# Prologue rescheduling: first layer-norm rows 2 and 3 move from ScalarE to GpSimd, and the PE, ScalarE, VectorE and GpSimd prologue sequences are reordered

A Trainium2 kernel in raw Bass, reviewed for correctness before it was run.

## The reference

~~~python
import numpy as np
import jax
import jax.numpy as jnp
def _softmax(x, axis=-1):
    return jax.nn.softmax(x, axis=axis)
def _gelu(x):
    return jax.nn.gelu(x, approximate=True)
def _silu(x):
    return jax.nn.silu(x)
def _sigmoid(x):
    return jax.nn.sigmoid(x)
def _layernorm(x, axis=-1, eps=1e-05):
    m = jnp.mean(x, axis=axis, keepdims=True)
    v = jnp.var(x, axis=axis, keepdims=True)
    return (x - m) / jnp.sqrt(v + eps)
def _scatter_add(tgt, idx, src, axis=0):
    return tgt.at[idx].add(src)
def _segment_sum(src, seg, n):
    return jax.ops.segment_sum(src, seg, n)
kernel_name = 'mk_flamingo_gated_d1_seqx_r4_cdca5e'
def setup_inputs(seed: int=0):
    np.random.seed(seed)
    _w = jnp.asarray
    def _rec_inputs():
        import jax
        import jax.numpy as jnp
        _rk = jax.random.key(seed)
        x = -0.0002928 + 1 * jax.random.normal(jax.random.fold_in(_rk, 1), (2, 512, 512), jnp.float32)
        _lenS = 512 - jax.random.randint(jax.random.fold_in(_rk, 7), (2,), 0, max(1, 512 // 4) + 1, jnp.int32)
        _lenS2 = 1024 - jax.random.randint(jax.random.fold_in(_rk, 8), (2,), 0, max(1, 1024 // 4) + 1, jnp.int32)
        _ctx_512P = jax.random.normal(jax.random.fold_in(_rk, 11), (2, 16, 128), jnp.float32)
        _ctx_512c = jax.random.dirichlet(jax.random.fold_in(_rk, 511), 0.3 * jnp.ones((16,), jnp.float32), (2, 1024))
        _ctx_512t = jnp.einsum('bsk,bkd->bsd', _ctx_512c, _ctx_512P)
        _ctx_512t = _ctx_512t * jax.lax.rsqrt(jnp.mean(jnp.square(_ctx_512t)) + 1e-12) * 0.953939
        ctx_512 = 0.000227908 + 0.99994 * (_ctx_512t + 0.3 * jax.random.normal(jax.random.fold_in(_rk, 611), (2, 1024, 128), jnp.float32))
        _g = jax.random.normal(jax.random.fold_in(_rk, 9001), (2, 1), jnp.float32)
        _g = jnp.sign(_g) * jnp.maximum(jnp.abs(_g), 1.0) + (_g == 0) * 1.0
        g_xattn = _g[0]
        g_ffn = _g[1]
        return (x, ctx_512, g_xattn, g_ffn)
    x, ctx_512, g_xattn, g_ffn = _rec_inputs()
    def _L0_xattn_setup():
        import jax, jax.numpy as jnp
        import numpy as np
        B, S, L = (2, 256, 256)
        DIM_Q, H, K, D_C, D_CQ, R = (512, 16, 128, 128, 384, 64)
        def _rope_tables(seq_len, dim, dtype):
            inv_freq = 1.0 / 10000.0 ** (jnp.arange(0, dim, 2, dtype=dtype) / dim)
            t = jnp.arange(seq_len, dtype=dtype)
            freqs = t[:, None] * inv_freq[None, :]
            sin = jnp.repeat(jnp.sin(freqs), 2, axis=-1)
            cos = jnp.repeat(jnp.cos(freqs), 2, axis=-1)
            return (sin, cos)
        def _rotate_half(x):
            h = x.shape[-1] // 2
            return jnp.concatenate([-x[..., h:], x[..., :h]], axis=-1)
        key = jax.random.key(seed)
        ks = jax.random.split(key, 8)
        s_in = 1.0 / np.sqrt(DIM_Q)
        s_k = 1.0 / np.sqrt(K)
        s_cq = 1.0 / np.sqrt(D_CQ)
        s_c = 1.0 / np.sqrt(D_C)
        return {'hidden_q': jax.random.normal(ks[0], (B, S, DIM_Q), jnp.float32), 'kv_c': jax.random.normal(ks[1], (B, L, D_C), jnp.float32), 'Wq': jax.random.normal(ks[2], (H * K, DIM_Q), jnp.float32) * s_in, 'w_kc_q': jax.random.normal(ks[3], (H, K, D_CQ), jnp.float32) * s_k, 'w_kc_kv': jax.random.normal(ks[4], (H, K, D_C), jnp.float32) * s_k, 'W_qr': jax.random.normal(ks[5], (H, D_CQ, R), jnp.float32) * s_cq / np.sqrt(R), 'W_kr': jax.random.normal(ks[6], (H, D_C, R), jnp.float32) * s_c, 'Wo': jax.random.normal(ks[7], (DIM_Q, H * K), jnp.float32) * s_k}
    _L0_xattn_all = _L0_xattn_setup()
    _L0_xattn_in = {k: v for k, v in _L0_xattn_all.items() if k in ('Wq', 'w_kc_q', 'w_kc_kv', 'W_qr', 'W_kr', 'Wo')}
    del _L0_xattn_all
    def _L0_ffn_setup():
        import jax, jax.numpy as jnp
        import numpy as np
        EPS = 1e-08
        def _rmsnorm(x, g):
            return g * (x * jax.lax.rsqrt(jnp.mean(x * x, axis=-1, keepdims=True) + EPS))
        def _act_quant(x):
            scale = 127.0 / jnp.clip(jnp.max(jnp.abs(x), axis=-1, keepdims=True), 0.0001, None)
            y = jnp.clip(jnp.round(x * scale), -128, 127) / scale
            return x + jax.lax.stop_gradient(y - x)
        def _ternary_quant(w):
            s = jnp.mean(jnp.abs(w))
            wq = jnp.round(jnp.tanh(w / (s + EPS))) * jnp.arctanh(s)
            return w + jax.lax.stop_gradient(wq - w)
        def _linear_bit(x, w, g):
            xq = _act_quant(_rmsnorm(x, g))
            wq = _ternary_quant(w)
            return jnp.einsum('bsd,od->bso', xq, wq)
        key = jax.random.key(seed)
        k = jax.random.split(key, 4)
        B, S, D, H = (4, 512, 512, 2048)
        std_up = float(np.sqrt(2.0 / (D + H)))
        std_dn = float(np.sqrt(2.0 / (H + D)))
        return {'x': jax.random.normal(k[0], (B, S, D), dtype=jnp.float32), 'w1': jax.random.normal(k[1], (H, D), dtype=jnp.float32) * std_up, 'g1': jnp.ones((D,), dtype=jnp.float32), 'w2': jax.random.normal(k[2], (H, D), dtype=jnp.float32) * std_up, 'g2': jnp.ones((D,), dtype=jnp.float32), 'w3': jax.random.normal(k[3], (D, H), dtype=jnp.float32) * std_dn, 'g3': jnp.ones((H,), dtype=jnp.float32)}
    _L0_ffn_all = _L0_ffn_setup()
    _L0_ffn_in = {k: v for k, v in _L0_ffn_all.items() if k in ('w1', 'g1', 'w2', 'g2', 'w3', 'g3')}
    del _L0_ffn_all
    return {'x': x, 'ctx_512': ctx_512, 'g_xattn': g_xattn, 'g_ffn': g_ffn, 'L0_xattn_Wq': _L0_xattn_in['Wq'], 'L0_xattn_w_kc_q': _L0_xattn_in['w_kc_q'], 'L0_xattn_w_kc_kv': _L0_xattn_in['w_kc_kv'], 'L0_xattn_W_qr': _L0_xattn_in['W_qr'], 'L0_xattn_W_kr': _L0_xattn_in['W_kr'], 'L0_xattn_Wo': _L0_xattn_in['Wo'], 'L0_ffn_w1': _L0_ffn_in['w1'], 'L0_ffn_g1': _L0_ffn_in['g1'], 'L0_ffn_w2': _L0_ffn_in['w2'], 'L0_ffn_g2': _L0_ffn_in['g2'], 'L0_ffn_w3': _L0_ffn_in['w3'], 'L0_ffn_g3': _L0_ffn_in['g3']}
def reference(x, ctx_512, g_xattn, g_ffn, L0_xattn_Wq, L0_xattn_w_kc_q, L0_xattn_w_kc_kv, L0_xattn_W_qr, L0_xattn_W_kr, L0_xattn_Wo, L0_ffn_w1, L0_ffn_g1, L0_ffn_w2, L0_ffn_g2, L0_ffn_w3, L0_ffn_g3):
    import jax
    import jax.numpy as jnp
    def _L0_xattn_ref(hidden_q, kv_c, Wq, w_kc_q, w_kc_kv, W_qr, W_kr, Wo):
        import jax, jax.numpy as jnp
        import numpy as np
        B, S, L = (2, 256, 256)
        DIM_Q, H, K, D_C, D_CQ, R = (512, 16, 128, 128, 384, 64)
        def _rope_tables(seq_len, dim, dtype):
            inv_freq = 1.0 / 10000.0 ** (jnp.arange(0, dim, 2, dtype=dtype) / dim)
            t = jnp.arange(seq_len, dtype=dtype)
            freqs = t[:, None] * inv_freq[None, :]
            sin = jnp.repeat(jnp.sin(freqs), 2, axis=-1)
            cos = jnp.repeat(jnp.cos(freqs), 2, axis=-1)
            return (sin, cos)
        def _rotate_half(x):
            h = x.shape[-1] // 2
            return jnp.concatenate([-x[..., h:], x[..., :h]], axis=-1)
        b, s, _ = hidden_q.shape
        l = kv_c.shape[1]
        q_hk = (hidden_q @ Wq.T).reshape(b, s, H, K)
        q_big = jnp.einsum('bshk,hkq->bshq', q_hk, w_kc_q)
        sin, cos = _rope_tables(l, D_C, kv_c.dtype)
        kv_rope = kv_c * cos[None] + _rotate_half(kv_c) * sin[None]
        q_r = jnp.einsum('bshq,hqr->bhsr', q_big, W_qr)
        k_r = jnp.einsum('bld,hdr->bhlr', kv_rope, W_kr)
        scores = jnp.einsum('bhsr,bhlr->bhsl', q_r, k_r)
        attn = jax.nn.softmax(scores, axis=-1)
        ctx_c = jnp.einsum('bhsl,bld->bhsd', attn, kv_rope)
        ctx_lat = jnp.einsum('bhsd,hkd->bshk', ctx_c, w_kc_kv)
        out = ctx_lat.reshape(b, s, H * K) @ Wo.T
        return out
    def _L0_ffn_ref(x, w1, g1, w2, g2, w3, g3):
        import jax, jax.numpy as jnp
        import numpy as np
        EPS = 1e-08
        def _rmsnorm(x, g):
            return g * (x * jax.lax.rsqrt(jnp.mean(x * x, axis=-1, keepdims=True) + EPS))
        def _act_quant(x):
            scale = 127.0 / jnp.clip(jnp.max(jnp.abs(x), axis=-1, keepdims=True), 0.0001, None)
            y = jnp.clip(jnp.round(x * scale), -128, 127) / scale
            return x + jax.lax.stop_gradient(y - x)
        def _ternary_quant(w):
            s = jnp.mean(jnp.abs(w))
            wq = jnp.round(jnp.tanh(w / (s + EPS))) * jnp.arctanh(s)
            return w + jax.lax.stop_gradient(wq - w)
        def _linear_bit(x, w, g):
            xq = _act_quant(_rmsnorm(x, g))
            wq = _ternary_quant(w)
            return jnp.einsum('bsd,od->bso', xq, wq)
        swish = jax.nn.silu(_linear_bit(x, w1, g1))
        x_v = _linear_bit(x, w2, g2)
        h = swish * x_v
        return _linear_bit(h, w3, g3)
    x = x + jnp.tanh(g_xattn[0]) * _L0_xattn_ref(_layernorm(x, axis=-1), ctx_512, L0_xattn_Wq, L0_xattn_w_kc_q, L0_xattn_w_kc_kv, L0_xattn_W_qr, L0_xattn_W_kr, L0_xattn_Wo)
    x = x + jnp.tanh(g_ffn[0]) * _L0_ffn_ref(_layernorm(x, axis=-1), L0_ffn_w1, L0_ffn_g1, L0_ffn_w2, L0_ffn_g2, L0_ffn_w3, L0_ffn_g3)
    return x
_drawn_inputs = setup_inputs
def setup_inputs(seed=0):
    import zlib
    import numpy as np
    out = dict(_drawn_inputs(seed))
    spreads = {'L0_ffn_g1': (1.0, 0.2), 'L0_ffn_g2': (1.0, 0.2), 'L0_ffn_g3': (1.0, 0.2)}
    factors = {}
    for name, (base, spread) in spreads.items():
        noise = np.random.default_rng([zlib.crc32(name.encode()), seed]).standard_normal(out[name].shape)
        drawn = base * np.exp(spread * noise) if base else spread * noise
        out[name] = jnp.asarray(drawn.astype(out[name].dtype))
    for name, factor in factors.items():
        out[name] = (out[name] * factor).astype(out[name].dtype)
    return out
~~~

## The kernel before

This version passed the check below.

Parts that the change does not touch are left out, as marked.

~~~python
from contextlib import ExitStack
import numpy as np
import concourse.bass as bass
from concourse import mybir
ALU = mybir.AluOpType
ACT = mybir.ActivationFunctionType
F32 = mybir.dt.float32
F32R = mybir.dt.float32r
BF16 = mybir.dt.bfloat16
FP8 = mybir.dt.float8e4
I32 = mybir.dt.int32
I16 = mybir.dt.int16
AX_X = mybir.AxisListType.X
P = 128
BATCH, SEQ, DIM = 2, 512, 512
LCTX, DC = 1024, 128
HEADS, HK, DCQ, R = 16, 128, 384, 64
FF = 2048
TOK = BATCH * SEQ
TT = TOK // P
ST = SEQ // P
LT = LCTX // P
DT = DIM // P
QT = DCQ // P
PAIRS = HEADS // 2
UNITS = 2 * HEADS
NF = 512
WPARTS = 4
WHALF = FF // 2
LN_EPS = 1e-05
RMS_EPS = 1e-08
QMAX = 127.0
MAGIC = 1.5 * 2.0 ** 23
HEADS_AT_ONCE = 2
SCORE_STEP = {3: (1, 1), 7: (2, 0)}
MAX_FIRST = {0: 0}
MAX_STEP = {0: 1, 3: 2, 4: 3}
EXP_STEP = {0: 0, 1: 1, 4: 2, 5: 3}
INV_STEP = {1: 0, 2: 1, 5: 2, 6: 3}
PV_STEP = [[(1, 6)], [(1, 7)], [], [(0, 0)], [(0, 1)], [(0, 2), (0, 3)], [(0, 4)], [(0, 5)]]
ET_RING = 4
CTX_STEP = 2
SUM_STEPS = {0: (5, 7), 1: (5,), 2: (5, 7), 3: (6,)}
TANH_STEPS = {w: (2, 6) for w in range(4)}
ROUND_STEPS = {w: (5, 7) for w in range(4)}
SUM_HALVES, QUANT_HALVES, SUM_PAIRS = 6, 8, 4
SIDE = [
# ... lines 48 to 52 left out
WK_AT = (1, 1)
# ... lines 54 to 60 left out
PROLOGUE_TASKS = [("m",), ("a",), ("k", 0, 0), ("k", 0, 1), ("q", 0, 0), ("q", 0, 1), ("q", 1), ("k", 1, 0), ("k", 1, 1)]
CTX_BANK = 3
PRO_BANK = (0, 1, CTX_BANK, 0, 2, 0, CTX_BANK, 0, CTX_BANK)
PRO_INDEX = {t: i for i, t in enumerate(PROLOGUE_TASKS)}
# ... lines 65 to 73 left out
ORDER = {"first": orders(True, False), "mid": orders(False, False), "last": orders(False, True)}
BATCH0, BATCH1 = ([("q", b), ("k", b, 0), ("k", b, 1)] for b in range(BATCH))
SIDE_PER_PAIR = len(ORDER["mid"])
SIDE_BASE = len(PROLOGUE_TASKS) - 2
HI_KINDS = ("q", "k", "b")
HI_ORDER = {v: {t: i for i, t in enumerate([t for t in o if t[0] in HI_KINDS])} for v, o in ORDER.items()}
HI_PER_PAIR = len(HI_ORDER["mid"])
HI_BASE = sum(t[0] in HI_KINDS for t in PROLOGUE_TASKS)
# ... lines 82 to 85 left out
BANKS = 3
PLACES = 51
# ... lines 88 to 96 left out
USERS = {v: bank_users(v == "first", v == "last") for v in ("first", "mid", "last")}
PLACE0 = {"first": PLACES - 1 - len(USERS["first"]), "mid": 0, "last": 0}
PLACE = {v: {u: PLACE0[v] + i for i, u in enumerate(us)} for v, us in USERS.items()}
# ... lines 100 to 111 left out
def build(nc, A):
    with ExitStack() as ctx:
        def sb(name, shape, dt=F32):
            return ctx.enter_context(nc.sbuf_tensor(name, shape, dt))
        def pst(name, shape, dt=F32):
            return ctx.enter_context(nc.psum_tensor(name, shape, dt))
        def sem(name):
            return ctx.enter_context(nc.semaphore(name))
# ... lines 120 to 123 left out
        E = sb("E", [P, 2, ST, LCTX])
# ... lines 125 to 127 left out
        W_INV = 54
# ... lines 129 to 148 left out
        def sa(name, shape, dt=F32):
            return att.enter_context(nc.sbuf_tensor(name, shape, dt))
# ... lines 151 to 209 left out
        XT_BANK = (ps_s4[:, 0, :], ps_s4[:, 1, :], ps_b[:, 1, :], ps_b[:, 2, :], ps_ctx[:, :], ps_b[:, 1, :], ps_b[:, 2, :], ps_b[:, 0, :])
        KVT_BANK = (ps_s4[:, 2, :], ps_s4[:, 3, :], ps_b[:, 1, :], ps_b[:, 2, :])
        xn = E[:, 1, :, :].rearrange("p a b -> p (a b)").rearrange("p (t d) -> p t d", d=DIM)
        early = wq8[:, :, :].rearrange("p a b -> p (a b)").bitcast(F32)
        kv_raw = early[:, 0:BATCH * LCTX].rearrange("p (b l d) -> p b l d", b=BATCH, d=DC)
        rot = early[:, BATCH * LCTX:2 * BATCH * LCTX].rearrange("p (b l d) -> p b l d", b=BATCH, d=DC)
        trig = w_stage[:, 0, 0:LT * DC].rearrange("p (c l d) -> p c l d", c=2, d=DC // 2)
        ld_x = [sem("ld_x" + str(i)) for i in range(TT // 2)]
        ld_ctx, ld_trig, ld_wq = [sem("ld_ctx0"), sem("ld_ctx1")], sem("ld_trig"), sem("ld_wq")
        ld_const, ld_gate = sem("ld_const"), sem("ld_gate")
        ld_qw, ld_kr, ld_bw, ld_g, ld_g3 = (sem(n) for n in ("ld_qw", "ld_kr", "ld_bw", "ld_g", "ld_g3"))
        ld_w = [sem("ld_w0"), sem("ld_w1")]
        dve_pro, pow_done, xnt_psum, xnt_copied = (sem(n) for n in ("dve_pro", "pow_done", "xnt_psum", "xnt_copied"))
        xn_dve, xn_act, xn_pool = (sem(n) for n in ("xn_dve", "xn_act", "xn_pool"))
        kv0_front, kv0_back, kv1_ready = (sem(n) for n in ("kv0_front", "kv0_back", "kv1_ready"))
        ln_var, ln_bias, rope_pool, kvlo_ready = (sem(n) for n in ("ln_var", "ln_bias", "rope_pool", "kvlo_ready"))
        kvhi_ready, kvt_psum, kvthi_ready, kvt_ready = (
            sem(n) for n in ("kvhi_ready", "kvt_psum", "kvthi_ready", "kvt_ready"))
        gate_ready, mz_zeroed = sem("gate_ready"), sem("mz_zeroed")
        side_done, side_hi, side_freed = sem("side_done"), sem("side_hi"), sem("side_freed")
        wkhi_ready, wk_ready = sem("wkhi_ready"), sem("wk_ready")
        scores_done, max_done, exp_done, inv_done, scaled = (
            sem(n) for n in ("scores_done", "max_done", "exp_done", "inv_done", "scaled"))
        et_done, ethi_done, et_split, pv_done, ctxhi_done, ctx_done = (
            sem(n) for n in ("et_done", "ethi_done", "et_split", "pv_done", "ctxhi_done", "ctx_done"))
        pool_passed, pe_passed, dve_passed, act_passed = (sem(n) for n in ("pool_passed", "pe_passed", "dve_passed", "act_passed"))
        w_taken, w_total, mean_chain, w_tanh_ready, w_tern_ready = (
            sem(n) for n in ("w_taken", "w_total", "mean_chain", "w_tanh_ready", "w_tern_ready"))
        x_dram = A["x"].rearrange("(t p) d -> p t d", p=P)
        out_dram = A["out"].rearrange("(t p) d -> p t d", p=P)
# ... lines 240 to 242 left out
        LAST_SIDE = SIDE_PER_PAIR * 7 + SIDE_BASE + len(ORDER["last"])
        def rope_parts(eng, b, ls):
# ... lines 245 to 247 left out
            def table(c, lo, hi):
                n = (hi - lo) // 2
                return trig[:, c, ls, lo // 2:hi // 2].rearrange("p l (i o) -> p l i o", o=1)\
                    .broadcast_to([P, ls.stop - ls.start, n, 2])
            return (lambda: eng.tensor_tensor(pairs(rot, 0, half), pairs(kv_raw, half, DC), table(1, 0, half), ALU.mult),
                    lambda: eng.tensor_tensor(pairs(rot, half, DC), pairs(kv_raw, 0, half), table(1, half, DC), ALU.mult),
                    lambda: eng.tensor_tensor(pairs(kv_raw, 0, DC), pairs(kv_raw, 0, DC), table(0, 0, DC), ALU.mult),
                    lambda: eng.tensor_tensor(kv_raw[:, b, ls, :], kv_raw[:, b, ls, :], rot[:, b, ls, :], ALU.add))
        FRONT, BACK, WHOLE = slice(0, LT // 2), slice(LT // 2, LT), slice(0, LT)
        def is0(p):
# ... lines 258 to 262 left out
        y_ready, yg_ready, yam_ready, yms_ready, yrms_ready, yfac_chain, q12_ready, ydeq_ready = (
            sem(n) for n in ("y_ready", "yg_ready", "yam_ready", "yms_ready", "yrms_ready",
                             "yfac_chain", "q12_ready", "ydeq_ready"))
        t12_done, q12T_ready, gate_done, up_done, sil_done, h_done, hg_done, ham_ready = (
            sem(n) for n in ("t12_done", "q12T_ready", "gate_done", "up_done", "sil_done", "h_done", "hg_done",
                             "ham_ready"))
        hms_ready, hms_scaled, hrms_ready, hfac_chain, q3_ready, t3_done, et_free = (
            sem(n) for n in ("hms_ready", "hms_scaled", "hrms_ready", "hfac_chain", "q3_ready",
                             "t3_done", "et_free"))
        hdeq_ready = sem("hdeq_ready")
        mm3_done, side_read, stored, ffn_chain, atanh_dve, atanh_act, ln2_var, ln2_done, ln2_bias = (
            sem(n) for n in ("mm3_done", "side_read", "stored", "ffn_chain", "atanh_dve", "atanh_act", "ln2_var",
                             "ln2_done", "ln2_bias"))
        HC = FF // NF
        HCH = 4
# ... lines 278 to 288 left out
        STATS_AT = {(1, 7): 0, (2, 7): 1, (3, 7): 2}
        NEGBIAS_AT = {(2, 1): 0, (3, 2): 1}
        NORM_AT = {(2, 2): (-2, 0), (2, 3): (-1, 1), (3, 4): (0, 0), (3, 6): (1, 1)}
        ROWMAX_AT = {(2, 4): (-2, 0), (2, 6): (-1, 1)}
        ROWQUANT_AT = {(2, 5): (-2, 0), (2, 7): (-1, 1)}
        ATANH_DVE_AT = {(0, 1): 0, (0, 5): 1, (1, 5): 2}
        ATANH_ACT_AT = {(0, 2): 0, (0, 6): 1}
        ROWDEQ_AT = {(2, 6): (-2, 0), (3, 0): (-1, 1)}
        TURN_AT = {(3, 0): (-1, 1), (3, 2): (0, 0)}
        TURNED_AT = {(3, 0): (-1, 1), (3, 2): (0, 0)}
        GATE_UP_AT = {(3, 1): 0, (3, 3): 1, (3, 5): 2, (3, 7): 3}
        SILU_AT = {(3, 2): 0, (3, 4): 1, (3, 6): 2}
        PRODUCT_AT = {(3, 2): 0, (3, 4): 1, (3, 6): 2}
        HMAX_AT = {(3, 4): 0, (3, 6): 1}
# ... lines 303 to 307 left out
        def ffn_sp(sp):
# ... lines 309 to 313 left out
            with sp.Fori(0, TT) as t:
                sp.wait_ge(side_read, t + (SIDE_READ0 + 1))
                sp.dma_start(out_dram[:, bass.ds(t, 1), :], x_sb[:, bass.ds(t, 1), :]).then_inc(stored, 16)
            sp.wait_ge(stored, 16 * TT)
        def ln2_root(pool, i):
            cols = LN2_GROUPS[i]
            pool.wait_ge(ln2_var, i + 1)
            nc.gpsimd.tensor_tensor(ln2_rstd[:, cols], ln2_eps[:, cols], minus_half[:, cols], ALU.pow).then_inc(ln2_done, 1)
        def rms_root(pool, i):
            cols = LN2_GROUPS[i]
            pool.wait_ge(yms_ready, i + 1)
            nc.gpsimd.tensor_tensor(y_rms[:, cols], y_ms[:, cols], minus_half[:, cols], ALU.pow).then_inc(yrms_ready, cols.stop - cols.start)
        def normed(pool, t, k):
            if not (isinstance(t, int) and t < 0):
                pool.wait_ge(q12_ready, t + 1)
            pool.wait_ge(y_ready, t + 3)
            for i in range(2):
                nc.gpsimd.tensor_tensor(yg[:, k, i, :], y_f[:, k, :], g12[:, i, :], ALU.mult).then_inc(yg_ready, 1)
        def gain(pool, t, k, c):
            cols = slice(c * NF, (c + 1) * NF)
            if c == 0 and not (isinstance(t, int) and t < 2):
                pool.wait_ge(q3_ready, t - 1)
            pool.wait_ge(h_done, 4 * t + (c + 1))
            nc.gpsimd.tensor_tensor(hg[:, k, cols], h_f[:, k, cols], g3[:, cols], ALU.mult).then_inc(hg_done, 1)
        def hidden_root(pool, t, k):
            ms = h_ms[:, k:k + 1]
            pool.wait_ge(hms_ready, t + 1)
            pool.sem_inc(pool_passed, 1)
            nc.gpsimd.tensor_scalar(ms, ms, 1.0 / FF, RMS_EPS, ALU.mult, ALU.add).then_inc(hms_scaled, 1)
            pool.wait_ge(hms_scaled, t + 1)
            nc.gpsimd.tensor_tensor(h_rms[:, k:k + 1], ms, minus_half[:, 0:1], ALU.pow).then_inc(hrms_ready, 1)
        def ffn_pool_early(pool, t):
            if t == 1:
# ... lines 347 to 397 left out
        def ffn_pe_early(pe, w, c):
            if (w, c) in TURN_AT:
                if TURN_AT[w, c][0] < 0:
                    pe.wait_ge(exp_done, ST * UNITS)
                turn_rows(pe, *TURN_AT[w, c])
            if (w, c) in GATE_UP_AT:
# ... lines 404 to 441 left out
        def norm_act(act, t, k):
# ... lines 443 to 445 left out
            nc.scalar.activation(y_f[:, k, :], x_tile(t + 2), ACT.Identity, bias=small[:, bass.ds(t + 218, 1)],
                                 scale=small[:, bass.ds(t + 210, 1)]).then_inc(y_ready, 1)
        def silu(act, t, k, c):
            if c == 0:
                act.wait_ge(ydeq_ready, t + 1)
            act.wait_ge(gate_done, 4 * t + (c + 1))
            nc.scalar.activation(sil[:, c % 2, :], ps_s4[:, c % 2, :], ACT.Silu,
                                 scale=y_deq[:, 2 * k:2 * k + 1]).then_inc(sil_done, 1)
        def turned_rows(act, t, k):
            act.wait_ge(t12_done, t + 2)
# ... lines 456 to 470 left out
        def ffn_act(act):
            t3 = ps_et.rearrange("p a b -> p (a b)").bitcast(I16).rearrange("p (a c) -> p a c", a=2)
            def step(t, k, mm=False, norm=False, turn=False, quant=False, out=False):
# ... lines 474 to 484 left out
                if quant:
                    if not (isinstance(t, int) and t < 3):
                        act.wait_ge(t3_done, 2 * t - 4)
                    act.wait_ge(hfac_chain, HCH * t)
                    nc.scalar.activation(qn3[:, 1 - k, :], hg[:, 1 - k, :], ACT.Copy, scale=h_fac[:, 1 - k:2 - k]).then_inc(q3_ready, 1)
                if mm:
                    hidden_square(act, t, k)
# ... lines 492 to 498 left out
        def ln2_stats(dve, i):
# ... lines 500 to 510 left out
            cols = LN2_GROUPS[i]
            nc.vector.tensor_scalar(ln2_eps[:, cols], ln2_mv[:, cols, 1], LN_EPS, None, ALU.add).then_inc(ln2_var, 1)
        def ln2_negbias(dve, i):
            cols = LN2_GROUPS[i]
# ... lines 515 to 518 left out
            link(dve, nc.vector.tensor_tensor(y_ms[:, cols], y_ms[:, cols], ln2_mv[:, cols, 1], ALU.mult))
            nc.vector.tensor_scalar(y_ms[:, cols], y_ms[:, cols], RMS_EPS, None, ALU.add).then_inc(yms_ready, 1)
        def atanh_part(dve, i):
            one_m, arg = f_scr[:, 9:12], f_scr[:, 0:3]
            if i == 0:
                nc.vector.tensor_scalar(one_m, w_mean, -1.0, 1.0, ALU.mult, ALU.add).then_inc(atanh_dve, 1)
                dve.wait_ge(atanh_dve, 1)
                nc.vector.reciprocal(f_scr[:, 12:15], one_m).then_inc(atanh_dve, 1)
                dve.wait_ge(atanh_dve, 2)
                nc.vector.tensor_scalar(f_scr[:, 15:18], w_mean, 1.0, None, ALU.add).then_inc(atanh_dve, 1)
                dve.wait_ge(atanh_dve, 3)
                nc.vector.tensor_tensor(arg, f_scr[:, 15:18], f_scr[:, 12:15], ALU.mult).then_inc(atanh_dve, 1)
            elif i == 1:
                dve.wait_ge(atanh_act, 1)
                nc.vector.tensor_scalar(f_atanh, f_scr[:, 3:6], 0.5, None, ALU.mult).then_inc(atanh_dve, 1)
                link(dve, nc.vector.tensor_tensor(f_scr[:, 15:18], f_scr[:, 15:18], one_m, ALU.mult))
                link(dve, nc.vector.reciprocal(f_scr[:, 12:15], f_scr[:, 15:18]))
# ... lines 536 to 576 left out
        def product(dve, t, k, c):
# ... lines 578 to 583 left out
            nc.vector.scalar_tensor_tensor(h_f[:, k, cols], ps_s4[:, 2 + c % 2, :], y_deq[:, 2 * k + 1:2 * k + 2],
                                           sil[:, c % 2, :], ALU.mult, ALU.mult).then_inc(h_done, 1)
        def chunk_max(dve, t, k, c):
            dve.wait_ge(hg_done, 4 * t + (c + 1))
# ... lines 588 to 609 left out
        def ffn_dve(dve):
            def hidden_scale(t, n):
# ... lines 612 to 616 left out
                if not (isinstance(t, int) and t < 2):
                    dve.wait_ge(side_read, t + (SIDE_READ0 - 2))
                nc.vector.tensor_tensor(h_deq[:, n:n + 1], h_am[:, n:n + 1], f_w127[:, 2:3], ALU.mult).then_inc(hdeq_ready, 1)
            def step(t, k, mm=False, norm=False, turn=False, quant=False, out=False):
                if isinstance(t, int) and t == 1:
# ... lines 622 to 659 left out
                if out:
                    dve.wait_ge(mm3_done, t - 1)
                    dve.wait_ge(hdeq_ready, t - 1)
                    x = x_tile(t - 2)
                    nc.vector.scalar_tensor_tensor(x, ps_side, h_deq[:, k:k + 1], x, ALU.mult, ALU.add).then_inc(side_read, 1)
            product(dve, 0, 0, 3)
            norm_max(dve, 0, 0)
# ... lines 667 to 681 left out
        def sp_pair(sp, p, variant, mode):
# ... lines 683 to 694 left out
            if is0(p):
                for ready in (kv0_front, kv0_back, kv1_ready):
                    sp.wait_ge(ready, 1)
            for g in range(SUM_HALVES if mode == "sum" else QUANT_HALVES):
                if not (is0(p) and g < 2):
# ... lines 700 to 705 left out
        def _(sp):
            def load_x(i):
                sp.dma_start(x_sb[:, 2 * i:2 * i + 2, :], x_dram[:, 2 * i:2 * i + 2, :]).then_inc(ld_x[i], 16)
            load_x(0)
            sp.dma_start(trig, trig_dram).then_inc(ld_trig, 16)
# ... lines 711 to 720 left out
            ffn_sp(sp)
        def pool_scale(pool, p, w, t):
            e = E[:, w % 2, t, :]
            k = (w % 2) * ST + t
            pool.wait_ge(inv_done, 16 * p + (4 * w + t + 1))
            pool.sem_inc(pool_passed, 1)
            nc.gpsimd.tensor_scalar(e, e, rowinv[:, k:k + 1], 1.0, ALU.mult, ALU.mult).then_inc(scaled, 1)
        def pool_unit(pool, p, w, last=False):
            for t in range(ST):
                pool_scale(pool, p, w, t)
                if last:
                    ffn_pool_early(pool, t)
        def pool_pair(pool, p, last=False):
            for w in range(4 - last):
                if last and w == 2:
                    ln2_root(pool, 0)
                pool_unit(pool, *next_unit(p, w), last=last and w == 2)
        @block.gpsimd
        def _(pool):
            pool.dma_start(g_raw[:, 0:1], A["g_x"].partition_broadcast(P)).then_inc(ld_gate, 16)
            pool.dma_start(g_raw[:, 1:2], A["g_f"].partition_broadcast(P)).then_inc(ld_gate, 16)
            def root(i):
                cols = LN1_GROUPS[i]
                pool.wait_ge(ln_var, i + 1)
                nc.gpsimd.tensor_tensor(ln_rstd[:, cols], ln_eps[:, cols], minus_half[:, cols], ALU.pow).then_inc(pow_done, 1)
            def normed_row(t):
                pool.wait_ge(pow_done, 3)
                nc.gpsimd.tensor_scalar(xn[:, t, :], x_sb[:, t, :], ln_mv[:, t, 0:1], ln_rstd[:, t:t + 1],
                                        ALU.subtract, ALU.mult).then_inc(xn_pool, 1)
            root(0)
            pool.wait_ge(ld_ctx[0], 16)
            pool.wait_ge(ld_trig, 16)
            turn_a, turn_b, scale, add = rope_parts(nc.gpsimd, 0, BACK)
            turn_a()
            turn_b().then_inc(rope_pool, 1)
            pool.wait_ge(rope_pool, 1)
            scale().then_inc(rope_pool, 1)
            pool.wait_ge(rope_pool, 2)
            add().then_inc(kv0_back, 1)
            root(1)
            pool.wait_ge(ld_ctx[1], 16)
            turn_a, turn_b, scale, add = rope_parts(nc.gpsimd, 1, WHOLE)
            turn_a()
            turn_b().then_inc(rope_pool, 1)
            root(2)
            normed_row(6)
            normed_row(7)
            pool_scale(pool, 0, 0, 0)
            pool.wait_ge(rope_pool, 3)
            scale().then_inc(rope_pool, 1)
            pool_scale(pool, 0, 0, 1)
            pool.wait_ge(rope_pool, 4)
            add().then_inc(kv1_ready, 1)
            pool_scale(pool, 0, 0, 2)
            pool_scale(pool, 0, 0, 3)
            pool_pair(pool, 0)
            with pool.Fori(1, 7) as p:
                pool_pair(pool, p)
            pool_pair(pool, 7, last=True)
            ffn_pool(pool)
        def out_matmuls(into, u, s):
            for h in range(2):
                cols = slice((2 * s + h) * P, (2 * s + h + 1) * P)
                nc.tensor.matmul(into, ctx_hi[:, u % 2, cols], b_hi[:, h, :], start=(h == 0), stop=False)
                nc.tensor.matmul(into, ctx_lo[:, u % 2, cols], b_hi[:, h, :], start=False, stop=False)
                last = nc.tensor.matmul(into, ctx_hi[:, u % 2, cols], b_lo[:, h, :], start=False, stop=(h == 1))
            return last
# ... lines 788 to 791 left out
        def side_matmuls(pe, p, variant, task, into, at=None):
# ... lines 793 to 841 left out
            last.then_inc(side_done, 1)
        def score_matmuls(pe, p, w, s):
            if not (is0(p) and w == 0 and s == 0):
                pe.wait_ge(exp_done, 16 * p + (4 * w + 2 * s))
# ... lines 846 to 883 left out
        def pe_pair(pe, p, variant, mean=False):
            for w in range(4):
                tasks = side_tasks(w, variant == "first", variant == "last")
                for c in range(LT):
# ... lines 888 to 894 left out
                    into = ps_b[:, bank_of(variant, ("turn", w, c)), :]
                    for s in range(ST):
                        last = nc.tensor.transpose(into[:, s * P:(s + 1) * P],
                                                   E[:, w % 2, s, c * P:(c + 1) * P], ident[:, :])
                    last.then_inc(et_done, 1)
                    ahead, half = SCORE_STEP.get(c, (4, 0))
                    if w + ahead < (4 if variant == "last" else 6) and ahead < 4:
                        if (w + ahead, half) == (2, 0) and not is0(p):
                            pe.wait_ge(side_freed, side_index(p, "mid", max(BATCH1, key=ORDER["mid"].get)) + (1 - SIDE_PER_PAIR))
                        elif (w + ahead, half) == (4, 0):
                            pe.wait_ge(side_freed, side_index(p, variant, max(BATCH0, key=ORDER[variant].get)) + 1)
                        score_matmuls(pe, *unit_ahead(p, w, ahead), half)
                    for back, tile in PV_STEP[c]:
                        if not (variant == "first" and w < back):
# ... lines 909 to 919 left out
            out_matmuls(ps_b[:, s % 3, :], 3, s).then_inc(side_done, 1)
        @block.tensor
        def _(pe):
            def task(i):
                side_matmuls(pe, 0, "first", PROLOGUE_TASKS[i], prologue_bank(i), at=i)
            def turn_kv(g, into):
                b, half = divmod(g, 2)
                pe.wait_ge(kv1_ready if b else (kv0_front, kv0_back)[half], 1)
                for l in range(4):
                    last = nc.tensor.transpose(into[:, l * P:(l + 1) * P], kv_raw[:, b, 4 * half + l, :], ident[:, :])
                last.then_inc(kvt_psum, 1)
            def turn_x(t, into):
                ready, count = {0: (xn_dve, 1), 1: (xn_dve, 2), 2: (xn_act, 1), 3: (xn_act, 2),
                                4: (xn_dve, 3), 5: (xn_dve, 4), 6: (xn_pool, 1), 7: (xn_pool, 2)}[t]
                pe.wait_ge(ready, count)
                for c in range(DT):
                    last = nc.tensor.transpose(into[:, c * P:(c + 1) * P], xn[:, t, c * P:(c + 1) * P], ident[:, :])
                last.then_inc(xnt_psum, 1)
            pe.wait_ge(ld_const, 16)
            task(0)
            turn_x(0, XT_BANK[0])
            turn_x(1, XT_BANK[1])
            turn_kv(0, KVT_BANK[0])
            turn_kv(1, KVT_BANK[1])
            task(1)
            task(2)
            task(3)
            task(4)
            pe.wait_ge(side_freed, 5)
            score_matmuls(pe, 0, 0, 0)
            turn_x(2, XT_BANK[2])
            turn_x(3, XT_BANK[3])
            task(5)
            turn_x(4, XT_BANK[4])
            pe.wait_ge(xnt_copied, 4)
            turn_x(5, XT_BANK[5])
            turn_x(6, XT_BANK[6])
            pe.wait_ge(side_freed, 6)
            turn_x(7, XT_BANK[7])
            score_matmuls(pe, 0, 0, 1)
            task(6)
            turn_kv(2, KVT_BANK[2])
            turn_kv(3, KVT_BANK[3])
            score_matmuls(pe, 0, 1, 0)
            task(7)
            pe.wait_ge(side_freed, 7)
            task(8)
            pe_pair(pe, 0, "first")
            with pe.Fori(1, 4) as p:
                pe_pair(pe, p, "mid")
            mean_matmul(pe)
            with pe.Fori(4, 7) as p:
                pe_pair(pe, p, "mid", mean=True)
            pe_pair(pe, 7, "last")
            for back, tile in PV_STEP[0] + PV_STEP[1]:
                pv_matmuls(pe, 7, 3, tile)
# ... lines 976 to 978 left out
        def side_high(act, p, variant, task, bank_in, at=None):
# ... lines 980 to 991 left out
            last.then_inc(side_hi, 1)
        def kv_high(act, b):
            if b == 0:
                act.wait_ge(kv0_front, 1)
# ... lines 996 to 998 left out
            copy_act(kv_hi[:, b, :, :], kv_raw[:, b, :, :]).then_inc(kvhi_ready, 1)
        def wk_high(act, ready):
            act.wait_ge(ld_kr, ready)
            copy_act(wk_hi[:, :, :], wkr_s[:, :, :]).then_inc(wkhi_ready, 1)
        def exp_tile(act, p, w, t):
            act.wait_ge(max_done, 16 * p + (4 * w + t + 1))
            k = (w % 2) * ST + t
            nc.scalar.activation(E[:, w % 2, t, :], ps_s[:, t % 2, :], ACT.Exp, bias=negmax[:, k:k + 1],
                                 accum_out=rowsum[:, k:k + 1]).then_inc(exp_done, 1)
        def ctx_high(act, p, w):
# ... lines 1009 to 1018 left out
        def tanh_half(act, p, g):
# ... lines 1020 to 1023 left out
            act.sem_inc(act_passed, 1)
            nc.scalar.activation(w_stage[:, half, :], w_stage[:, half, :], ACT.Tanh, scale=small[:, bass.ds(p + (W_INV - SUM_PAIRS), 1)])\
                .then_inc(w_tanh_ready, 1)
        def act_pair(act, p, variant, mode):
            g = 0
            for w in range(4):
                for c in range(LT):
# ... lines 1031 to 1043 left out
                    if (w, c) == KV1_AT and variant == "first":
                        kv_high(act, 1)
                    if c in SUM_STEPS[w] and mode == "sum":
                        sum_half(act, p, g)
# ... lines 1048 to 1054 left out
        def _(act):
            act.dma_start(ident[:, :], A["ident"]).then_inc(ld_const, 16)
            act.dma_start(kv_raw[:, 0, :, :], ctx_dram[:, 0, :, :]).then_inc(ld_ctx[0], 16)
            load_q(act, 0)
            load_kr(act, 0)
            load_wq(act, 0)
            def task(i):
                side_high(act, 0, "first", PROLOGUE_TASKS[i], prologue_bank(i), at=i)
            def kvt_high(g):
                b, half = divmod(g, 2)
                act.wait_ge(kvt_psum, g + 1)
                copy_act(kvT_hi[:, b, half * NF:(half + 1) * NF], KVT_BANK[g]).then_inc(kvthi_ready, 1)
            def xnt_copy(t):
                act.wait_ge(xnt_psum, t + 1)
                copy_act(xnT[:, :, t * P:(t + 1) * P], XT_BANK[t].rearrange("p (c s) -> p c s", c=DT)).then_inc(xnt_copied, 1)
            def normed_row(t):
                nc.scalar.activation(xn[:, t, :], x_sb[:, t, :], ACT.Identity, bias=ln_nbias[:, t:t + 1],
                                     scale=ln_rstd[:, t:t + 1]).then_inc(xn_act, 1)
            wk_high(act, 16)
            xnt_copy(0)
            xnt_copy(1)
            kvt_high(0)
            kvt_high(1)
            act.wait_ge(ln_bias, 1)
            normed_row(2)
            normed_row(3)
            for i in (2, 3, 4):
                task(i)
            xnt_copy(2)
            xnt_copy(3)
            exp_tile(act, 0, 0, 0)
            exp_tile(act, 0, 0, 1)
            task(5)
            for t in range(4, TT):
                xnt_copy(t)
            kv_high(act, 0)
            exp_tile(act, 0, 0, 2)
            exp_tile(act, 0, 0, 3)
            task(6)
            kvt_high(2)
            kvt_high(3)
            task(7)
            task(8)
            act.wait_ge(ld_gate, 32)
            nc.scalar.activation(g_tanh, g_raw, ACT.Tanh).then_inc(gate_ready, 1)
            act_pair(act, 0, "first", "sum")
            with act.Fori(1, 4) as p:
                act_pair(act, p, "mid", "sum")
            with act.Fori(4, 7) as p:
                act_pair(act, p, "mid", "quant")
            act_pair(act, 7, "last", None)
            silu(act, 0, 0, 3)
            ctx_high(act, 7, 3)
            ffn_act(act)
        def lo_part(out, full, hi):
            return nc.vector.tensor_tensor(out, full, hi.bitcast(F32), ALU.subtract)
        def side_low(dve, p, variant, task, bank_in, at=None, hi_at=None):
            kind = task[0]
# ... lines 1113 to 1130 left out
            else:
                x = x_sb[:, 2 * task[1] + task[2], :]
                last = nc.vector.scalar_tensor_tensor(x, bank_in, g_tanh[:, 0:1], x, ALU.mult, ALU.add)
            last.then_inc(side_freed, 1)
        def kv_low(dve, b):
            dve.wait_ge(kvhi_ready, b + 1)
            lo_part(kv_lo[:, b, :, :], kv_raw[:, b, :, :], kv_hi[:, b, :, :]).then_inc(kvlo_ready, 1)
        def wk_low(dve, ready):
            dve.wait_ge(wkhi_ready, ready)
            lo_part(wk_lo[:, :, :], wkr_s[:, :, :], wk_hi[:, :, :]).then_inc(wk_ready, 1)
        def max_tile(dve, p, w, t):
            dve.wait_ge(scores_done, 16 * p + (4 * w + t + 1))
            k = (w % 2) * ST + t
            nc.vector.tensor_reduce(negmax[:, k:k + 1], ps_s[:, t % 2, :], AX_X, ALU.max, negate=True).then_inc(max_done, 1)
        def inv_tile(dve, p, w, t):
            dve.wait_ge(exp_done, 16 * p + (4 * w + t + 1))
            k = (w % 2) * ST + t
            nc.vector.reciprocal(rowinv[:, k:k + 1], rowsum[:, k:k + 1]).then_inc(inv_done, 1)
        def ctx_low(dve, p, w):
# ... lines 1150 to 1152 left out
        def round_half(dve, p, g):
# ... lines 1154 to 1157 left out
            dve.sem_inc(dve_passed, 1)
            nc.vector.tensor_scalar(w_tern[:, :], w_stage[:, half, :], MAGIC, MAGIC, ALU.add, ALU.subtract, saturate=False)\
                .then_inc(w_tern_ready, 1)
            dve.wait_ge(w_tern_ready, rounded + (g + 1))
            at = p * (WPARTS * FF // 4) + (j * FF // 4 + half * WHALF // 4 - SUM_PAIRS * WPARTS * FF // 4)
            nc.vector.tensor_copy(wq8_words[:, bass.ds(at, WHALF // 4)], w_tern[:, :].bitcast(I32)).then_inc(w_taken, 1)
        def dve_pair(dve, p, variant, mode):
            g = 0
            for w in range(4):
                scores = not (variant == "last" and w == 3)
                for c in range(LT):
# ... lines 1169 to 1187 left out
                    if (w, c) == KV1_AT and variant == "first":
                        kv_low(dve, 1)
                    if quant:
                        round_half(dve, p, g)
# ... lines 1192 to 1195 left out
        def _(dve):
            count = [0]
            def link(ins):
                count[0] += 1
                ins.then_inc(dve_pro, 1)
                dve.wait_ge(dve_pro, count[0])
            nc.vector.memset(mz[:, :, :], 0.0).then_inc(mz_zeroed, 1)
            nc.vector.memset(minus_half, -0.5)
            def stats(i):
                cols = LN1_GROUPS[i]
                for t in range(TT)[cols]:
                    if t % 2 == 0:
                        dve.wait_ge(ld_x[t // 2], 16)
                    last = nc.vector.bn_stats(ln_st[:, t, :], x_sb[:, t, :])
                link(last)
                for t in range(TT)[cols]:
                    last = nc.vector.bn_aggr(ln_mv[:, t, :], ln_st[:, t, :])
                link(last)
                nc.vector.tensor_scalar(ln_eps[:, cols], ln_mv[:, cols, 1], LN_EPS, None, ALU.add).then_inc(ln_var, 1)
            def normed_row(t):
                nc.vector.tensor_scalar(xn[:, t, :], x_sb[:, t, :], ln_mv[:, t, 0:1], ln_rstd[:, t:t + 1],
                                        ALU.subtract, ALU.mult).then_inc(xn_dve, 1)
            def task(i):
                side_low(dve, 0, "first", PROLOGUE_TASKS[i], prologue_bank(i), at=i, hi_at=i - 2)
            def kvt_low(g):
                b, hf = divmod(g, 2)
                cols = slice(hf * NF, (hf + 1) * NF)
                dve.wait_ge(kvthi_ready, g + 1)
                lo_part(kvT_lo[:, b, cols], KVT_BANK[g], kvT_hi[:, b, cols]).then_inc(kvt_ready, 1)
            stats(0)
            dve.wait_ge(pow_done, 1)
            normed_row(0)
            normed_row(1)
            task(0)
            dve.wait_ge(ld_ctx[0], 16)
            dve.wait_ge(ld_trig, 16)
            turn_a, turn_b, scale, add = rope_parts(nc.vector, 0, FRONT)
            turn_a()
            link(turn_b())
            link(scale())
            add().then_inc(kv0_front, 1)
            stats(1)
            wk_low(dve, 1)
            kvt_low(0)
            kvt_low(1)
            task(1)
            dve.wait_ge(pow_done, 2)
            cols = LN1_GROUPS[1]
            nc.vector.scalar_tensor_tensor(ln_nbias[:, cols], ln_mv[:, cols, 0], -1.0, ln_rstd[:, cols], ALU.mult, ALU.mult)\
                .then_inc(ln_bias, 1)
            task(2)
            task(3)
            task(4)
            stats(2)
            max_tile(dve, 0, 0, 0)
            max_tile(dve, 0, 0, 1)
            dve.wait_ge(pow_done, 3)
            normed_row(4)
            inv_tile(dve, 0, 0, 0)
            normed_row(5)
            inv_tile(dve, 0, 0, 1)
            task(5)
            kv_low(dve, 0)
            max_tile(dve, 0, 0, 2)
            max_tile(dve, 0, 0, 3)
            inv_tile(dve, 0, 0, 2)
            task(6)
            inv_tile(dve, 0, 0, 3)
            kvt_low(2)
            kvt_low(3)
            task(7)
            task(8)
            dve.wait_ge(gate_ready, 1)
            dve_pair(dve, 0, "first", "sum")
            with dve.Fori(1, 4) as p:
                dve_pair(dve, p, "mid", "sum")
            dve.wait_ge(w_total, 1)
            nc.vector.tensor_reduce(w_mean, mean_psum.rearrange("p (j c) -> p j c", j=3), AX_X, ALU.add).then_inc(mean_chain, 1)
            dve.wait_ge(mean_chain, 1)
            nc.vector.tensor_scalar(w_mean, w_mean, -2.0 / (DIM * FF), None, ALU.mult).then_inc(mean_chain, 1)
            dve.wait_ge(mean_chain, 2)
            nc.vector.tensor_scalar(w_eps, w_mean, RMS_EPS, None, ALU.add).then_inc(mean_chain, 1)
            dve.wait_ge(mean_chain, 3)
            nc.vector.reciprocal(w_inv, w_eps).then_inc(mean_chain, 1)
# ... lines 1280 to 1290 left out
def kernel(**inputs):
# ... lines 1292 to 1313 left out
    aps = {k[3:]: nc.dram_tensor(k, v.shape, mybir.dt.from_np(v.dtype), kind="ExternalInput").ap() for k, v in arrays.items()}
    aps["out"] = nc.dram_tensor("out", (TOK, DIM), F32, kind="ExternalOutput").ap()
# ... lines 1316 to 1319 left out
~~~

## The change

The change shortens the prologue before the attention pairs begin. GpSimd takes over normalising token tiles 2 and 3, using a multiply-add form (`ln_rstd`, `ln_nbias`) for all its rows, and VectorE produces the negative bias for both later groups in a `negbias` helper. ScalarE is relieved of those rows. The second half of the first score unit, the batch-1 context transposes and the batch-0 rope are issued earlier, while the high/low split of the batch-0 context moves later, closer to its use.

~~~diff
--- before.py
+++ after.py
@@ -219,9 +219,9 @@
         ld_const, ld_gate = sem("ld_const"), sem("ld_gate")
         ld_qw, ld_kr, ld_bw, ld_g, ld_g3 = (sem(n) for n in ("ld_qw", "ld_kr", "ld_bw", "ld_g", "ld_g3"))
         ld_w = [sem("ld_w0"), sem("ld_w1")]
         dve_pro, pow_done, xnt_psum, xnt_copied = (sem(n) for n in ("dve_pro", "pow_done", "xnt_psum", "xnt_copied"))
-        xn_dve, xn_act, xn_pool = (sem(n) for n in ("xn_dve", "xn_act", "xn_pool"))
+        xn_dve, xn_pool = sem("xn_dve"), sem("xn_pool")
         kv0_front, kv0_back, kv1_ready = (sem(n) for n in ("kv0_front", "kv0_back", "kv1_ready"))
         ln_var, ln_bias, rope_pool, kvlo_ready = (sem(n) for n in ("ln_var", "ln_bias", "rope_pool", "kvlo_ready"))
         kvhi_ready, kvt_psum, kvthi_ready, kvt_ready = (
             sem(n) for n in ("kvhi_ready", "kvt_psum", "kvthi_ready", "kvt_ready"))
@@ -743,11 +743,11 @@
                 cols = LN1_GROUPS[i]
                 pool.wait_ge(ln_var, i + 1)
                 nc.gpsimd.tensor_tensor(ln_rstd[:, cols], ln_eps[:, cols], minus_half[:, cols], ALU.pow).then_inc(pow_done, 1)
             def normed_row(t):
-                pool.wait_ge(pow_done, 3)
-                nc.gpsimd.tensor_scalar(xn[:, t, :], x_sb[:, t, :], ln_mv[:, t, 0:1], ln_rstd[:, t:t + 1],
-                                        ALU.subtract, ALU.mult).then_inc(xn_pool, 1)
+                pool.wait_ge(ln_bias, 1 if t < ST else 2)
+                nc.gpsimd.tensor_scalar(xn[:, t, :], x_sb[:, t, :], ln_rstd[:, t:t + 1], ln_nbias[:, t:t + 1],
+                                        ALU.mult, ALU.add).then_inc(xn_pool, 1)
             root(0)
             pool.wait_ge(ld_ctx[0], 16)
             pool.wait_ge(ld_trig, 16)
             turn_a, turn_b, scale, add = rope_parts(nc.gpsimd, 0, BACK)
@@ -757,23 +757,23 @@
             scale().then_inc(rope_pool, 1)
             pool.wait_ge(rope_pool, 2)
             add().then_inc(kv0_back, 1)
             root(1)
+            normed_row(2)
+            normed_row(3)
             pool.wait_ge(ld_ctx[1], 16)
             turn_a, turn_b, scale, add = rope_parts(nc.gpsimd, 1, WHOLE)
             turn_a()
             turn_b().then_inc(rope_pool, 1)
+            pool.wait_ge(rope_pool, 3)
+            scale().then_inc(rope_pool, 1)
             root(2)
             normed_row(6)
             normed_row(7)
-            pool_scale(pool, 0, 0, 0)
-            pool.wait_ge(rope_pool, 3)
-            scale().then_inc(rope_pool, 1)
-            pool_scale(pool, 0, 0, 1)
             pool.wait_ge(rope_pool, 4)
             add().then_inc(kv1_ready, 1)
-            pool_scale(pool, 0, 0, 2)
-            pool_scale(pool, 0, 0, 3)
+            for t in range(ST):
+                pool_scale(pool, 0, 0, t)
             pool_pair(pool, 0)
             with pool.Fori(1, 7) as p:
                 pool_pair(pool, p)
             pool_pair(pool, 7, last=True)
@@ -928,10 +928,10 @@
                 for l in range(4):
                     last = nc.tensor.transpose(into[:, l * P:(l + 1) * P], kv_raw[:, b, 4 * half + l, :], ident[:, :])
                 last.then_inc(kvt_psum, 1)
             def turn_x(t, into):
-                ready, count = {0: (xn_dve, 1), 1: (xn_dve, 2), 2: (xn_act, 1), 3: (xn_act, 2),
-                                4: (xn_dve, 3), 5: (xn_dve, 4), 6: (xn_pool, 1), 7: (xn_pool, 2)}[t]
+                ready, count = {0: (xn_dve, 1), 1: (xn_dve, 2), 2: (xn_pool, 1), 3: (xn_pool, 2),
+                                4: (xn_dve, 3), 5: (xn_dve, 4), 6: (xn_pool, 3), 7: (xn_pool, 4)}[t]
                 pe.wait_ge(ready, count)
                 for c in range(DT):
                     last = nc.tensor.transpose(into[:, c * P:(c + 1) * P], xn[:, t, c * P:(c + 1) * P], ident[:, :])
                 last.then_inc(xnt_psum, 1)
@@ -944,23 +944,23 @@
             task(1)
             task(2)
             task(3)
             task(4)
+            turn_x(2, XT_BANK[2])
             pe.wait_ge(side_freed, 5)
             score_matmuls(pe, 0, 0, 0)
-            turn_x(2, XT_BANK[2])
             turn_x(3, XT_BANK[3])
             task(5)
             turn_x(4, XT_BANK[4])
+            score_matmuls(pe, 0, 0, 1)
             pe.wait_ge(xnt_copied, 4)
             turn_x(5, XT_BANK[5])
             turn_x(6, XT_BANK[6])
             pe.wait_ge(side_freed, 6)
             turn_x(7, XT_BANK[7])
-            score_matmuls(pe, 0, 0, 1)
-            task(6)
             turn_kv(2, KVT_BANK[2])
             turn_kv(3, KVT_BANK[3])
+            task(6)
             score_matmuls(pe, 0, 1, 0)
             task(7)
             pe.wait_ge(side_freed, 7)
             task(8)
@@ -1066,19 +1066,13 @@
                 copy_act(kvT_hi[:, b, half * NF:(half + 1) * NF], KVT_BANK[g]).then_inc(kvthi_ready, 1)
             def xnt_copy(t):
                 act.wait_ge(xnt_psum, t + 1)
                 copy_act(xnT[:, :, t * P:(t + 1) * P], XT_BANK[t].rearrange("p (c s) -> p c s", c=DT)).then_inc(xnt_copied, 1)
-            def normed_row(t):
-                nc.scalar.activation(xn[:, t, :], x_sb[:, t, :], ACT.Identity, bias=ln_nbias[:, t:t + 1],
-                                     scale=ln_rstd[:, t:t + 1]).then_inc(xn_act, 1)
             wk_high(act, 16)
             xnt_copy(0)
             xnt_copy(1)
             kvt_high(0)
             kvt_high(1)
-            act.wait_ge(ln_bias, 1)
-            normed_row(2)
-            normed_row(3)
             for i in (2, 3, 4):
                 task(i)
             xnt_copy(2)
             xnt_copy(3)
@@ -1086,14 +1080,14 @@
             exp_tile(act, 0, 0, 1)
             task(5)
             for t in range(4, TT):
                 xnt_copy(t)
-            kv_high(act, 0)
             exp_tile(act, 0, 0, 2)
             exp_tile(act, 0, 0, 3)
-            task(6)
             kvt_high(2)
             kvt_high(3)
+            task(6)
+            kv_high(act, 0)
             task(7)
             task(8)
             act.wait_ge(ld_gate, 32)
             nc.scalar.activation(g_tanh, g_raw, ACT.Tanh).then_inc(gate_ready, 1)
@@ -1211,8 +1205,13 @@
                 for t in range(TT)[cols]:
                     last = nc.vector.bn_aggr(ln_mv[:, t, :], ln_st[:, t, :])
                 link(last)
                 nc.vector.tensor_scalar(ln_eps[:, cols], ln_mv[:, cols, 1], LN_EPS, None, ALU.add).then_inc(ln_var, 1)
+            def negbias(i):
+                cols = LN1_GROUPS[i]
+                dve.wait_ge(pow_done, i + 1)
+                nc.vector.scalar_tensor_tensor(ln_nbias[:, cols], ln_mv[:, cols, 0], -1.0, ln_rstd[:, cols], ALU.mult, ALU.mult)\
+                    .then_inc(ln_bias, 1)
             def normed_row(t):
                 nc.vector.tensor_scalar(xn[:, t, :], x_sb[:, t, :], ln_mv[:, t, 0:1], ln_rstd[:, t:t + 1],
                                         ALU.subtract, ALU.mult).then_inc(xn_dve, 1)
             def task(i):
@@ -1225,45 +1224,42 @@
             stats(0)
             dve.wait_ge(pow_done, 1)
             normed_row(0)
             normed_row(1)
-            task(0)
             dve.wait_ge(ld_ctx[0], 16)
             dve.wait_ge(ld_trig, 16)
             turn_a, turn_b, scale, add = rope_parts(nc.vector, 0, FRONT)
             turn_a()
             link(turn_b())
             link(scale())
             add().then_inc(kv0_front, 1)
+            task(0)
             stats(1)
             wk_low(dve, 1)
             kvt_low(0)
             kvt_low(1)
+            negbias(1)
             task(1)
-            dve.wait_ge(pow_done, 2)
-            cols = LN1_GROUPS[1]
-            nc.vector.scalar_tensor_tensor(ln_nbias[:, cols], ln_mv[:, cols, 0], -1.0, ln_rstd[:, cols], ALU.mult, ALU.mult)\
-                .then_inc(ln_bias, 1)
             task(2)
             task(3)
             task(4)
             stats(2)
             max_tile(dve, 0, 0, 0)
             max_tile(dve, 0, 0, 1)
-            dve.wait_ge(pow_done, 3)
+            negbias(2)
             normed_row(4)
             inv_tile(dve, 0, 0, 0)
             normed_row(5)
             inv_tile(dve, 0, 0, 1)
             task(5)
-            kv_low(dve, 0)
             max_tile(dve, 0, 0, 2)
             max_tile(dve, 0, 0, 3)
             inv_tile(dve, 0, 0, 2)
-            task(6)
             inv_tile(dve, 0, 0, 3)
             kvt_low(2)
             kvt_low(3)
+            task(6)
+            kv_low(dve, 0)
             task(7)
             task(8)
             dve.wait_ge(gate_ready, 1)
             dve_pair(dve, 0, "first", "sum")
~~~

## The check

The check is the build for the chip, then a run in the instruction-level simulator with its race detector on. The run must end, and the outputs must be finite and agree with the reference within bounds. The ways it can end:

A. it passes
B. a data race: two accesses to the same memory (SBUF, PSUM or DRAM) that nothing orders, a PSUM bank conflict among them
C. a semaphore race: a wait that different increments can meet, or an increment or clear that is not ordered with a wait and can change what the wait sees
D. deadlock or hang: instructions wait on each other for ever, whether the build finds the cycle, the simulator stops, or the run times out
E. NaN or inf turns up in an output or on the way
F. wrong values: finite, but they differ from the reference by more than the check allows
G. a read of memory that was never written or still holds another tile's data, or an access out of bounds
H. the build refuses the kernel: no space, an operand or instruction that the hardware rules do not allow, or a check of the builder such as low-precision accumulation
I. the chip stops the program with an error

## The review, before the run

**GpSimd norm rows: safe.** `negbias(1)` raises `ln_bias` to 1 and `negbias(2)` raises it to 2. GpSimd waits `1 if t < ST else 2`, so rows 2 and 3 need 1 and rows 6 and 7 need 2. `ln_rstd` is GpSimd's own output; its order goes through `pow_done`, VectorE and `ln_bias`. `x_sb` is covered by `ld_x`, then the statistics, then `ln_var`. The form `x*rstd + (-mean*rstd)` is the same arithmetic that ScalarE used. `ln_nbias` is now written for the third group too; its allocation is not shown and is assumed to hold eight columns.

**`xn_pool` counts: safe.** Issue order is 2, 3, 6, 7, and `turn_x` waits 1, 2, 3, 4. No use of `xn_act` remains in the visible code.

**`rope_pool`: safe.** The values stay 1, 2, 3, 4, and `add` still waits 4.

**Cycles: none found.**
- `negbias(1)` needs `root(1)`, which needs `stats(1)`; that precedes it on VectorE.
- `turn_x(2)` needs GpSimd row 2, which does not wait on a later PE step.
- `score_matmuls(pe, 0, 0, 1)` waits for `exp_done` 2. ScalarE reaches this after `xnt_copy(3)`, and `turn_x(3)` is already issued.
- `kv1_ready` now precedes every `pool_scale`.

**`turn_x(2)` into `ps_b[:, 1, :]`.** It now precedes `pe.wait_ge(side_freed, 5)`. The earlier user of that bank is task 1 (`"a"`). Task 4 (`"q"`) presumably consumes its result and so waits for `side_freed` 2. Probably safe.

**`turn_x(3)`, `turn_x(4)`, `turn_x(7)`: safe.** Their banks were used by tasks 4, 2 and 5. The waits for `side_freed` 5, 5 and 6 cover them.

**`turn_kv(2)` and `turn_kv(3)`: least trusted.** `KVT_BANK[2]` is `ps_b[:, 1, :]`, which is also `XT_BANK[5]`. `KVT_BANK[3]` is `ps_b[:, 2, :]`, which is also `XT_BANK[6]`. ScalarE reads these banks in `xnt_copy(5)` and `xnt_copy(6)`, which raise `xnt_copied` to 6 and 7.

Before the change `task(6)`, the batch-1 query projection, stood between. It reads `xnT` for tiles 4 to 7, so it must wait for all eight copies, and that wait also released the two banks. Now `task(6)` comes after both transposes. From `turn_x(5)` to `turn_kv(2)` the PE waits only on:
- `xnt_copied` 4, which covers tiles 0 to 3;
- `xn_dve` 4, `xn_pool` 3 and `xn_pool` 4, which concern the SBUF rows;
- `side_freed` 6, task 5 on VectorE, whose ScalarE half precedes `xnt_copy(4)`;
- `kv1_ready`, a GpSimd add that follows rows 6 and 7.

None of these follows `xnt_copy(5)` or `xnt_copy(6)`. The PE write and the ScalarE read of one PSUM bank are unordered. The Trainium skill's "PSUM — Partial Sum Buffer" page treats such an overlap of engines on one bank and quadrant as a collision. Even if the copy usually finishes first, no semaphore proves it.

**Second exposure: `score_matmuls(pe, 0, 0, 1)`.** It now precedes `pe.wait_ge(side_freed, 6)`. Query tiles 2 and 3 come from task 5, whose high part ScalarE writes just after `exp_tile(act, 0, 0, 1)` and whose low part VectorE writes later. `exp_done` 2 proves neither. Unless the hidden body of `score_matmuls` waits, this may read query columns not yet written, which would be another race.

**Delayed `kv_high(0)` and `kv_low(0)`: safe.** Both remain ahead of the pair loops, and the `kvhi_ready` and `kvlo_ready` order is kept.

**Space and operand rules.** No new buffer is added; one semaphore is removed.

Chances: A 8%, B 78%, C 1%, D 3%, E 4%, F 2%, G 3%, H 1%, I 0%.

Forecast: B

## The result

The version failed with a data race.

~~~text
PsumBankConflict: PSUM bank conflict (core 0): PE WRITE(ps_b) and the earlier Activation READ(ps_b) both use PSUM bank 6, partitions 0-31, and nothing orders them: the earlier instruction is Activation instruction #21 and engine PE is only synchronized with Activation instructions through #19. Two engines may not access one 2048-byte PSUM bank within the same 32-partition quadrant at the same time, reads included and whether or not their bytes overlap (here partitions 0-127 on Activation and 0-127 on PE): the bank is one single-ported RAM per partition and the hardware does not arbitrate. On trn2 the NEFF runs to completion and NRT reports TRAINIUM_NC_ERROR_TYPE_PSUM_COLLISION (NRT_EXEC_COMPLETED_WITH_ERR, code 1004), a colliding read can return corrupted data and a colliding Activation or DVE write is mostly dropped; measured for every pairing of a PE write, an Activation read or write and a DVE read or write in one block, clean across quadrants and across banks. Order the two with a semaphore wait, or put them on different banks. (neuron-cc's scheduler fences such pairs, in a pass concourse does not run; Tile serializes the accesses to each PSUM bank.)
Prior Instruction I-3827 : ACT Activation wait:S[xnt_psum]>=6 out=[dt.float32@xnT_set+640:[[4096, 128], [1024, 4], [1, 128]]] in=[dt.float32@ps_b_set+512:[[1536, 128], [1, 512]], 0, 1, 0] func=ActivationFunctionType.Copy  update:S[xnt_copied]++1
Current Instruction I-838 :  PE Matmult wait:S[kv1_ready]>=1 out=[dt.float32@ps_b_set+512:[[1536, 128], [1, 128]]] in=[dt.float32@ident_set:[[128, 128], [1, 128]], dt.float32@wq8_set+1024:[[6144, 128], [1, 128]]] start_tensor_calc=True stop_tensor_calc=True is_transpose=True tile_size=(128, 128) tile_position=(0, 0) 
~~~

## The repair

A later version passed the same check. Against the failing version:

~~~diff
--- before.py
+++ after.py
@@ -951,19 +951,21 @@
             turn_x(3, XT_BANK[3])
             task(5)
             turn_x(4, XT_BANK[4])
             score_matmuls(pe, 0, 0, 1)
             pe.wait_ge(xnt_copied, 4)
             turn_x(5, XT_BANK[5])
             turn_x(6, XT_BANK[6])
             pe.wait_ge(side_freed, 6)
             turn_x(7, XT_BANK[7])
+            pe.wait_ge(xnt_copied, 6)
             turn_kv(2, KVT_BANK[2])
+            pe.wait_ge(xnt_copied, 7)
             turn_kv(3, KVT_BANK[3])
             task(6)
             score_matmuls(pe, 0, 1, 0)
             task(7)
             pe.wait_ge(side_freed, 7)
             task(8)
             pe_pair(pe, 0, "first")
             with pe.Fori(1, 4) as p:
                 pe_pair(pe, p, "mid")
~~~

## Why

**The fault.** Two lines of the reordered PE prologue, `turn_kv(2, KVT_BANK[2])` and `turn_kv(3, KVT_BANK[3])`, reuse PSUM banks that ScalarE may still be reading. `KVT_BANK[2]` is `ps_b[:, 1, :]`, which is also `XT_BANK[5]`. `KVT_BANK[3]` is `ps_b[:, 2, :]`, which is also `XT_BANK[6]`. ScalarE reads those banks in `xnt_copy(5)` and `xnt_copy(6)`, which raise `xnt_copied` to 6 and 7.

**Reading the message.** The earlier instruction waits on `xnt_psum>=6` and writes `xnT_set+640`. Since 640 is 5 * 128, it is `xnt_copy(5)`. It reads `ps_b_set+512`, the second 512-column bank of `ps_b`, reported as PSUM bank 6.

The later instruction is a transpose that waits on `kv1_ready>=1`, reads `wq8_set+1024` and writes `ps_b_set+512`. `kv_raw` lies in the `wq8` memory with `b` outermost, and one batch takes 8 * 128 = 1024 columns. So this is the first transpose of `turn_kv(2)`: batch 1, tile 0.

**What PE had waited for.** At that point the visible waits prove this much about ScalarE:
- `score_matmuls(pe, 0, 0, 1)` waits for `exp_done` 2, which covers the first two `exp_tile` calls.
- `pe.wait_ge(xnt_copied, 4)` covers tiles 0 to 3.
- `pe.wait_ge(side_freed, 6)` covers task 5 on VectorE, which should follow ScalarE's part of task 5: the body of `side_low` is left out, but its `hi_at=i - 2` points to such a wait.
- `kv1_ready` and `xn_pool` come from GpSimd, whose waits lead back to no later ScalarE copy.

ScalarE then issues `xnt_copy(4)` and `xnt_copy(5)` directly after task 5. That fits the message: instruction #21 is the read, and PE is synchronised only through #19, which would be the end of task 5.

**Why the earlier version passed.** There, `task(6)`, which is `("q", 1)`, stood between `turn_x(7, XT_BANK[7])` and `turn_kv(2, KVT_BANK[2])`. The body of `side_matmuls` is left out. A projection of batch 1 needs `xnT` tiles 4 to 7, so the likely order was a wait there for all eight copies. The change moved `task(6)` behind both context transposes, and that order was lost.

**The repair.** It adds `pe.wait_ge(xnt_copied, 6)` before `turn_kv(2)` and `pe.wait_ge(xnt_copied, 7)` before `turn_kv(3)`. Each waits for exactly the copy that empties the bank about to be rewritten, so it cures the hazard and does not merely quiet the check. No cycle arises: both copies need only `turn_x(5)` and `turn_x(6)`, which PE has already issued, and earlier work. No line of the repair is unrelated.

The run reported only the conflict in the first bank. By the code, the second bank had the same missing order. A repair with the first wait alone was not run.

**Not part of the fault.** The move of rows 2 and 3 to GpSimd, the new `negbias`, the `rope_pool` order, the later `kv_high`/`kv_low` and the earlier `score_matmuls(pe, 0, 0, 1)` all remain in the version that passed.

**Not settled.** The exact wait inside `task(6)` is not shown.

## On a chip

Yes, whenever the two overlap in time: the Trainium skill's PSUM page says a TensorE write and a ScalarE read on one bank and quadrant at once are not arbitrated, raise error 1004 and mostly give the reader wrong data. By the code, a copy that ran late could also take context transposes into `xnT` in place of token tile 5. How often the two would overlap in time on a chip is not shown.

## The review in hindsight

The review named the cause and the right letter. The deciding step was comparing `KVT_BANK` with `XT_BANK`, and then listing every PE wait between `turn_x(5)` and `turn_kv(2)` to show that "None of these follows `xnt_copy(5)` or `xnt_copy(6)`." It also saw that moving `task(6)` removed an order that nothing had stated openly. The message names exactly that pair for the first bank, and the repair adds exactly the two missing waits.

One suspicion did not hold. The "Second exposure" claimed that `score_matmuls(pe, 0, 0, 1)`, placed before `pe.wait_ge(side_freed, 6)`, may read query columns not yet written. The repaired version keeps that order and passed with the race detector on. The review did condition the claim on the hidden body of `score_matmuls`, so it is a false alarm stated with a reserve.

## What to carry to other kernels

When a step is moved within one engine's program, list the waits inside that step and ask which later instructions relied on them, not only whether the step itself is still ready. For each PSUM bank that appears under two names, find each engine's last reader of the old contents and the semaphore value it raises, and check that the next write is ordered behind that value. A wait that shows the new input is ready, such as `kv1_ready` here, need not show that the output bank is free.
